# A change to a kernel

A Trainium2 kernel in raw Bass. Each change is traced through the code before it is run; then its result is given, and at the end why.

## The inputs

From the reference program:

~~~python
kernel_name = 'mk_lm_tower_d2_tok_ids512_r4_0f3d0c'
~~~

The reference program's inputs, by name, type and shape:

~~~text
x: int32 [4, 512]
L0_tok_emb_table: float32 [16, 89]
L0_tok_proj_w: float32 [528, 39]
L0_tok_proj_b: float32 [39]
L0_attn_W_q: float32 [8, 128, 64]
L0_attn_W_k: float32 [8, 128, 64]
L0_attn_W_v: float32 [8, 128, 64]
L0_attn_W_o: float32 [8, 64, 128]
L0_ffn_router_w: float32 [128, 4]
L0_ffn_router_b: float32 [4]
L0_ffn_enc_w1: float32 [4, 128, 256]
L0_ffn_enc_b1: float32 [4, 256]
L0_ffn_enc_w2: float32 [4, 256, 256]
L0_ffn_enc_b2: float32 [4, 256]
L0_ffn_enc_g: float32 [4, 256]
L0_ffn_enc_beta: float32 [4, 256]
L0_ffn_attn_in_w: float32 [4, 256, 768]
L0_ffn_attn_in_b: float32 [4, 768]
L0_ffn_attn_out_w: float32 [4, 256, 256]
L0_ffn_attn_out_b: float32 [4, 256]
L0_ffn_lstm_wi_f: float32 [4, 256, 1024]
L0_ffn_lstm_wh_f: float32 [4, 256, 1024]
L0_ffn_lstm_b_f: float32 [4, 1024]
L0_ffn_lstm_wi_b: float32 [4, 256, 1024]
L0_ffn_lstm_wh_b: float32 [4, 256, 1024]
L0_ffn_lstm_b_b: float32 [4, 1024]
L0_ffn_sig_w1: float32 [4, 512, 256]
L0_ffn_sig_b1: float32 [4, 256]
L0_ffn_sig_w2: float32 [4, 256, 256]
L0_ffn_sig_b2: float32 [4, 256]
L0_ffn_tan_w1: float32 [4, 512, 256]
L0_ffn_tan_b1: float32 [4, 256]
L0_ffn_tan_w2: float32 [4, 256, 256]
L0_ffn_tan_b2: float32 [4, 256]
L0_ffn_dec_w1: float32 [4, 256, 256]
L0_ffn_dec_b1: float32 [4, 256]
L0_ffn_dec_w2: float32 [4, 256, 128]
L0_ffn_dec_b2: float32 [4, 128]
L0_ffn_dec_g: float32 [4, 128]
L0_ffn_dec_beta: float32 [4, 128]
L1_attn_A_log: float32 [64]
L1_attn_B_mat: float32 [64, 128]
L1_attn_C_mat: float32 [128, 64]
L1_attn_D_vec: float32 [128]
L1_attn_dt_w: float32 [1, 128]
L1_attn_dt_b: float32 [1]
L1_attn_gamma: float32 [128]
L1_attn_beta: float32 [128]
L1_ffn_W1: float32 [128, 128]
L1_ffn_b1: float32 [128]
L1_ffn_W2: float32 [128, 128]
L1_ffn_b2: float32 [128]
~~~

## The kernel

This version passes the check below. Parts that the changes do not touch are left out, as marked.

~~~python
import concourse.bass as bass
from concourse import mybir
from contextlib import ExitStack
import numpy as np
F32 = mybir.dt.float32
BF16 = mybir.dt.bfloat16
F32R = mybir.dt.float32r
I32 = mybir.dt.int32
ALU = mybir.AluOpType
ACT = mybir.ActivationFunctionType
AX = mybir.AxisListType
P = 128
B, S, D = 4, 512, 128
TOK = B * S
TILES = TOK // P
BT = S // P
EPS = 1e-5
VOCAB, D_EMB = 16, 89
# ... lines 19 to 22 left out
BF = B * N_FRAMES
AH, ADK = 8, 64
E, DM, NH, DH = 4, 256, 16, 16
KH = DM // P
G4 = 4 * DM
NST = 64
def columns(*widths):
    at, out = 0, {}
# ... lines 31 to 35 left out
ATT, ATT_W = columns(("aow", KH * DM), ("wi", 2 * KH * G4))
POST, POST_W = columns(("sw1", 2 * KH * DM), ("tw1", 2 * KH * DM), ("sw2", KH * DM), ("tw2", KH * DM),
                       ("dw1", KH * DM), ("dw2", KH * D))
COLS = {n: KH * i for i, n in enumerate(("eb1", "eg", "ebeta", "qb", "kb", "aob", "sb1", "tb1", "sb2", "tb2", "db1"))}
BLOCKS = G4 // P
COLS["lb"] = KH * len(COLS)
COLS_W = COLS["lb"] + 2 * BLOCKS
# ... lines 43 to 61 left out
class Core:
    def __init__(self, nc, ctx):
        self.nc, self.ctx = nc, ctx
        self.bank = [ctx.enter_context(nc.psum_tensor(f"bank{i}", [P, 512], F32)) for i in range(8)]
        self.h = self.sb(ctx, "h", [P, TILES, D])
        self.xn = self.sb(ctx, "xn", [P, TILES, D])
        self.xT = self.sb(ctx, "xT", [P, TOK])
        self.ident = self.sb(ctx, "ident", [P, P])
        self.route = self.sb(ctx, "route", [P, TILES, E])
    def sb(self, ctx, name, shape, dt=F32):
        return ctx.enter_context(self.nc.sbuf_tensor(name, shape, dt))
    def sems(self, tag, names):
        made = [self.stage.enter_context(self.nc.semaphore(f"{tag}_{n}")) for n in names.split()]
        self.made += made
        return made
# ... lines 77 to 81 left out
def embed(core, d):
    nc = core.nc
    half = BF // 2 * VOCAB
    with ExitStack() as ctx:
# ... lines 86 to 100 left out
        bias = core.sb(ctx, "bias", [1, D])
        up = core.sb(ctx, "up", [BF, TOK])
        ones = core.sb(ctx, "ones", [1, P])
        loaded, zeroed, placed, cast, hot, dft_done, squared, summed, mag_ready, enc_done, enc_ready, h_done, h_kept = \
# ... lines 105 to 215 left out
def causal_attention(core, d):
# ... lines 217 to 223 left out
    with ExitStack() as ctx:
# ... lines 225 to 254 left out
        with nc.Block() as block:
# ... lines 256 to 265 left out
            def _(pe):
# ... lines 267 to 278 left out
                def score(u):
# ... lines 280 to 283 left out
                    lo, hi = qt * P, (qt + 1) * P
# ... lines 285 to 294 left out
                def turn(pair, piece):
# ... lines 296 to 306 left out
                    for head in range(2):
                        for kt in range(BT):
# ... lines 309 to 311 left out
                            for qt in range(kt, BT):
                                lo = at + (qt - kt) * P
# ... lines 314 to 316 left out
                def values(pair):
# ... lines 318 to 320 left out
                    for kt in (0, 1, 3, 2):
# ... lines 322 to 328 left out
                        for head in range(2):
                            piece, at = turned_at(head, kt)
# ... lines 331 to 421 left out
            def _(act):
# ... lines 423 to 426 left out
                def exponent(u):
                    pair, qt = divmod(u, BT)
                    for head in range(2):
# ... lines 430 to 432 left out
                        nc.scalar.activation(p[:, pair % 2, head, qt, 0:width(qt)],
                                             bank[SCORE_BANKS[u % 2][head]][:, 0:width(qt)], ACT.Exp,
                                             bias=negmax[:, pair % 2, qt, head:head + 1],
# ... lines 436 to 510 left out
def experts_encode(core, d):
    nc, bank = core.nc, core.bank
    with ExitStack() as ctx:
        steps = E * B
        w = core.sb(ctx, "ew", [P, 2, ENC_W])
        cols = core.sb(ctx, "ecols", [P, 2, COLS_W])
# ... lines 517 to 549 left out
        with nc.Block() as block:
            @block.sync
            def _(sp):
                def load_expert(e):
                    half = e % 2
# ... lines 555 to 655 left out
            def _(dve):
                def norm(b):
                    if b % B == 0:
                        half = b // B % 2
# ... lines 660 to 662 left out
                    for pair in range(2):
                        dve.wait_ge(h2_mm, 2 * b + pair + 1)
                        nc.vector.tensor_tensor(h2[:, b % 2, 2 * pair:2 * pair + 2],
                                                bank[2 + pair][:].rearrange("p (t n) -> p t n", t=2), rows[:, b // B % 2, 0],
                                                ALU.add).then_inc(h2_kept, 1)
# ... lines 668 to 674 left out
                    nc.vector.tensor_scalar(var[:], mv[:, :, 1], EPS, None, ALU.add).then_inc(var_done, 1)
# ... lines 676 to 678 left out
                    for t in range(BT):
                        nc.vector.tensor_scalar(hn[:, b % 2, t], h2[:, b % 2, t], mv[:, t, 0:1], rstd[:, t:t + 1],
                                                ALU.subtract, ALU.mult).then_inc(normed, 1)
# ... lines 682 to 687 left out
                def last_parts(b):
                    for side in (1, 0):
                        dve.wait_ge(part2[side], b + 1)
                        nc.vector.tensor_tensor(parts[:, b % 2, side, 2], rest[:, side], parts[:, b % 2, side, 1],
                                                ALU.subtract).then_inc(part3[side], 1)
                norm(0)
                for b in range(steps):
                    for c in range(KH):
# ... lines 696 to 698 left out
                        nc.vector.tensor_scalar(qk[:, 1, c], bank[6 + c][:], col(b, "kb", c), None,
                                                ALU.add).then_inc(k_kept, 1)
# ... lines 701 to 708 left out
                    for pair in range(2):
                        dve.wait_ge(v_mm, 2 * b + pair + 1)
                        nc.vector.tensor_tensor(
                            vx[:, b % 2, 2 * pair:2 * pair + 2, :, 0:DH].rearrange("p t h r -> p (t h) r"),
                            bank[4 + pair][:].rearrange("p (t r) -> p t r", r=DH),
                            rows[:, b // B % 2, 1].rearrange("p t (h r) -> p (t h) r", r=DH), ALU.add).then_inc(v_kept, 1)
# ... lines 715 to 719 left out
            def _(act):
# ... lines 721 to 742 left out
                for b in range(steps):
# ... lines 744 to 746 left out
                    for k in range(KH):
                        nc.scalar.activation(hT[:, b % 2, k], bank[4 + k][:], ACT.Identity, scale=col(b, "eg", k),
                                             bias=col(b, "ebeta", k)).then_inc(hT_kept, 1)
# ... lines 750 to 756 left out
                    for c in range(KH):
# ... lines 758 to 760 left out
                        nc.scalar.activation(qk[:, 0, c], bank[6 + c][:], ACT.Identity, scale=float(DH) ** -0.5,
                                             bias=qbs[:, b // B % 2, c:c + 1]).then_inc(q_kept, 1)
# ... lines 763 to 767 left out
ZX_STEPS = 16
SLABS = E * B
PARTS = 3
PIECES, PIECE = 2 * (E // 2) * KH, 2 * G4
SHARE = 512
SHARES = PIECES * PIECE // SHARE
SHARES_IN = 3
def experts_attend(core, d):
    nc, bank = core.nc, core.bank
    core.zs_first = core.sb(core.ctx, "lzsfirst", [P, S // ZX_STEPS, BLOCKS, ZX_STEPS])
# ... lines 778 to 790 stand in the diff
        vx = core.sb(ctx, "bvx", [P, 2, BT, NH, DH + 1])
        pT = core.parts[:, 0:RING_END].bitcast(F32).rearrange("p (r t s) -> p r t s", r=RING, t=BT)
# ... lines 793 to 796 left out
        o = core.zx_first[:, 1].rearrange("p g n t -> p (g n t)").rearrange("p (c s) -> p c s", c=4)
        inv = core.sb(ctx, "binv", [P, BT, NH])
# ... lines 799 to 809 stand in the diff
                  "oturned inverted on onturned oTkept amm akept zmm zkept")
        qk_in = core.sems("ba", "qkin0 qkin1")
        vx_in = core.sems("ba", "vxin0 vxin1")
# ... lines 813 to 818 stand in the diff
        SPLIT_AT, SPLIT_SLABS = 12, -(-SHARES // SHARES_IN)
        PRODUCTS_IN_STEP = (1, 2, 1, 2, 1, 2, 1, 2, 1, 2, 1)
        LAST_STEP = HEADS + 6
        LATE_BANKS = (7, 5, 0, 1)
        def products_of(j):
# ... lines 824 to 827 left out
            first = sum(PRODUCTS_IN_STEP[:at])
            return slab, first, first + PRODUCTS_IN_STEP[at]
        def turned_in(j):
            slab = (j - TURN_AT) // NH - 1
            return (slab, (j - TURN_AT) % NH) if 0 <= slab < SLABS - 1 else (slab, -1)
        def product_bank(slab, n):
            return bank[LATE_BANKS[n % len(LATE_BANKS)] if slab == SLABS - 1 else 7]
        def turn_bank(slab, n):
            return bank[(2, 3, 4, 7)[n] if slab == SLABS - 1 else 7]
        def project_bank(slab, n):
            return bank[(4, 7)[n] if slab == SLABS - 1 else 7]
        with nc.Block() as block:
            @block.sync
            def _(sp):
                def load_heads(slab, half):
                    heads = slice(half * NH // 2, (half + 1) * NH // 2)
                    for side, dst in ((0, qp), (1, kp)):
                        for n, pair in enumerate(PAIRS):
                            src = d["qk"][slab, side, pair[side]].rearrange("(h r) n -> r h n", r=DH)
                            sp.dma_start(dst[n * DH:(n + 1) * DH, heads], src[:, heads]).then_inc(qk_in[half], 16)
                def load_values(slab):
                    sp.dma_start(vx[:, slab % 2].rearrange("p t h r -> p (t h r)"), d["vx"][slab]
                                 ).then_inc(vx_in[slab % 2], 16)
                def load_out_weights(e):
# ... lines 852 to 864 stand in the diff
                    first = group * SHARES_IN
                    n = min(SHARES_IN, SHARES - first)
                    sp.dma_start(wh[:, 0:n].rearrange("p n c -> p (n c)"),
                                 d["wh"][:, first * SHARE:(first + n) * SHARE]).then_inc(wh_in, 16)
                def store_shares(group):
# ... lines 870 to 900 stand in the diff
                        load_heads(slab, 1)
                    if slab == SLABS:
                        sp.wait_ge(scored_t, BT * NH * SLABS)
                        load_parts(RING_END, PIECES * PARTS * PIECE)
# ... lines 905 to 915 stand in the diff
                        load_values(slab + 1)
                        sp.wait_ge(scored_t, BT * NH * slab + BT * NH // 2)
# ... lines 918 to 921 left out
                        load_shares(slab)
                    if 0 < slab < SLABS:
# ... lines 924 to 945 stand in the diff
                    h = j % NH
                    if qt == 0 and h % (NH // 2) == 0:
# ... lines 948 to 980 left out
                def turn_values(slab, qt):
                    if qt == 0:
                        pe.wait_ge(o_kept, 4 * (slab + 1))
                        if slab > 0:
                            pe.wait_ge(z_kept, NH * slab)
# ... lines 986 to 1000 left out
                def project(slab, m):
# ... lines 1002 to 1005 left out
                    elif slab < SLABS - 1:
                        pe.wait_ge(a_kept, KH * slab + m)
                    for k in range(KH):
                        at = ATT["aow"] + k * DM + m * P
                        last = nc.tensor.matmul(project_bank(slab, m)[:], w[:, at:at + P], oT[:, k], start=k == 0,
                                                stop=k == KH - 1)
                    last.then_inc(a_mm, 1)
                def product(slab, n, k):
                    way, block = divmod(n, BLOCKS)
                    if k == 0:
                        held = len(LATE_BANKS) if slab == SLABS - 1 else 1
                        if n == 0:
                            pe.wait_ge(a_kept, KH * (slab + 1))
# ... lines 1019 to 1028 stand in the diff
                for j in range(LAST_STEP):
                    slab, at = turned_in(j)
                    made, first, end = products_of(j)
                    if j < HEADS:
                        score(j, 0)
                        score(j, 1)
                    if 2 <= j < HEADS + 2:
# ... lines 1036 to 1039 left out
                    elif at == 2:
# ... lines 1041 to 1079 left out
            def _(dve):
# ... lines 1081 to 1095 left out
                                            inv[:, qt].unsqueeze(2).broadcast_to([P, NH, DH]), ALU.mult).then_inc(on_done, 1)
                def keep_product(slab, n):
                    way, block = divmod(n, BLOCKS)
# ... lines 1099 to 1109 stand in the diff
                for j in range(LAST_STEP + 1):
                    slab, at = turned_in(j)
                    earlier, first_before, end_before = products_of(j - 1)
                    made, first, end = products_of(j)
                    if end_before > first_before + 1:
                        keep_product(earlier, end_before - 1)
                    if at == 1:
                        divide(slab, 0)
                    elif at == 2:
# ... lines 1119 to 1124 stand in the diff
                    if at == 1:
                        divide(slab, 1)
                    elif at == 2:
# ... lines 1128 to 1136 stand in the diff
            def _(pool):
                def split(j):
                    negated = negmax[:, j % NH]
# ... lines 1140 to 1147 left out
                    nc.gpsimd.tensor_tensor(rest[:], negated, parts[0], ALU.subtract).then_inc(rested, 1)
                    pool.wait_ge(rested, j + 1)
                    nc.gpsimd.tensor_copy(parts[1], rest[:]).then_inc(part2, 1)
                    pool.wait_ge(part2, j + 1)
                    nc.gpsimd.tensor_tensor(parts[2], rest[:], parts[1], ALU.subtract).then_inc(part3, 1)
# ... lines 1153 to 1163 stand in the diff
                        nc.gpsimd.tensor_copy(part_of[0], share).then_inc(wh_step, 1)
                    elif phase == 1:
                        nc.gpsimd.tensor_tensor(share, share, part_of[0], ALU.subtract).then_inc(wh_step, 1)
                    elif phase == 2:
# ... lines 1168 to 1175 stand in the diff
                        split_weights(k)
            @block.scalar
            def _(act):
# ... lines 1179 to 1193 left out
                def keep_divided(slab, k):
                    act.wait_ge(on_turned, KH * slab + k + 1)
                    if k == 0 and slab > 0:
                        act.wait_ge(a_mm, KH * slab)
                    nc.scalar.activation(oT[:, k], turn_bank(slab, k)[:], ACT.Copy).then_inc(oT_kept, 1)
                def keep_projected(slab, m):
                    act.wait_ge(a_mm, KH * slab + m + 1)
                    if m == 0 and slab > 0:
# ... lines 1202 to 1209 stand in the diff
                        keep_values((j - 10) // 4)
                    if at == 4:
                        keep_divided(slab, 1)
                    elif at == 5:
                        keep_projected(slab, 1)
                    if 2 <= j < HEADS + 2:
# ... lines 1216 to 1219 left out
                    elif at == 4:
                        keep_projected(slab, 0)
                    if 2 <= j < HEADS + 2:
# ... lines 1223 to 1228 left out
                for m in range(KH):
                    keep_projected(SLABS - 1, m)
# ... lines 1231 to 1236 left out
HS_STEPS = 32
TURN = 2 * HS_STEPS
def recurrence(core, d):
    nc, bank = core.nc, core.bank
    chains = len(CHAINS)
# ... lines 1242 to 1248 stand in the diff
        z = core.sb(ctx, "lz", [P, chains, 4, UNITS])
        gate = core.sb(ctx, "lgate", [P, chains, 3, UNITS])
        gc = core.sb(ctx, "lgc", [P, chains, 2, UNITS])
# ... lines 1252 to 1257 left out
        def part_of_state(x, m):
            at = x * 2 * KH * 4 * ROWS_OF_8 + m * ROWS_OF_8
            return bass.AP(state[:].tensor, at, [[width, P], [4 * ROWS_OF_8, KH], [KH * 4 * ROWS_OF_8 + B, 2], [1, B]])
        def top_of_state(x, m):
            at = 2 * (x * 2 * KH * 4 * ROWS_OF_8 + m * ROWS_OF_8) + 1
            return bass.AP(whole.tensor, at, [[2 * width, P], [8 * ROWS_OF_8, KH], [2 * (KH * 4 * ROWS_OF_8 + B), 2], [2, B]])
        def units(a):
            return a.rearrange("p (k e b) -> p k e b", k=KH, e=2)
        def four(name):
            return core.sems("ls", " ".join(f"{name}{x}" for x in range(chains)))
        (made, turned, paired, summed, gated, multiplied, celled, tanhed, stated, rest1, ready, placed) = (
            four(n) for n in ("made", "turned", "paired", "summed", "gated", "multiplied", "celled", "tanhed", "stated", "rest1",
# ... lines 1270 to 1276 stand in the diff
        mem = core.xT[:].rearrange("p (k s) -> p k s", k=4)
# ... lines 1278 to 1286 stand in the diff
                         hs[:, way, buf].rearrange("p k g t -> p (k g) t")).then_inc(signal, 16)
        def load_first_states(sp, way):
            lo = (0, HS_STEPS)[way]
            sp.wait_ge(hs_out[way][0], 16 * (S // TURN) + 1)
            sp.dma_start(mem[:, 2 * way:2 * way + 2, lo:lo + S - HS_STEPS],
                         d["hs"][way, :, 0, 0, :, lo:lo + S - HS_STEPS].rearrange("k p t -> p k t")
                         ).then_inc(core.mem_first, 16)
        with nc.Block() as block:
# ... lines 1295 to 1311 left out
            def _(dve):
                def turn_products(x, t):
                    dve.wait_ge(made[x], t + 1)
                    nc.vector.transpose(tz[:, x].rearrange("p (n w) -> p n w", w=SLOT)[:, :, 0:32],
                                        bank[x][:, 0:256].rearrange("p (n c) -> p n c", n=BLOCKS)).then_inc(turned[x], 1)
                def sum_pairs(x, t):
# ... lines 1318 to 1320 left out
                    nc.vector.tensor_tensor(half[:, x], rows[:, 1:3], rows[:, 3:5], ALU.add).then_inc(paired[x], 1)
                def sum_halves(x, t):
                    dve.wait_ge(paired[x], t + 1)
                    nc.vector.tensor_tensor(z[:, x].rearrange("p g u -> p (g u)"),
                                            half[:, x, 0].rearrange("p n r -> p (n r)"),
                                            half[:, x, 1].rearrange("p n r -> p (n r)"), ALU.add).then_inc(summed[x], 1)
# ... lines 1327 to 1329 left out
                def cell(x, t):
                    dve.wait_ge(multiplied[x], t + 2)
                    nc.vector.tensor_tensor(gc[:, x, 1], prod[:, x, 0], prod[:, x, 1], ALU.add).then_inc(celled[x], 1)
# ... lines 1333 to 1375 left out
            def _(pool):
                nc.gpsimd.memset(state[:], 0.0).then_inc(zeroed, 1)
                pool.wait_ge(zeroed, 1)
                for x in range(2):
                    pool.sem_inc(ready[x], 1)
                for tile in (gate, gc, tc, prod):
                    nc.gpsimd.memset(tile[:], 0.0).then_inc(zeroed, 1)
                pool.wait_ge(zeroed, 5)
# ... lines 1384 to 1392 left out
                for way in range(2):
                    for buf in range(2):
                        pool.sem_inc(hs_out[way][buf], 1)
# ... lines 1396 to 1401 left out
                def place_input(x, i):
                    way, g = CHAINS[x]
                    at = i % ZX_STEPS if way == 0 else ZX_STEPS - 1 - i % ZX_STEPS
                    rows = tz[:, x].rearrange("p (n w) -> p n w", n=BLOCKS)[:, :, 32:32 + ROWS_OF_8]
                    nc.gpsimd.tensor_copy(rows, zx[i // ZX_STEPS % 2][:, way, 8 * g:8 * g + 8, :, at].rearrange(
                        "p r n -> p n r")).then_inc(placed[x], 1)
                for t in range(S):
# ... lines 1409 to 1415 stand in the diff
                        keep_state(x, (t - 1) % TURN)
                        place_input(x, t)
# ... lines 1418 to 1427 left out
            def _(sp):
# ... lines 1429 to 1432 left out
                def store_and_load(turn, more):
                    for c in range(TURN // ZX_STEPS):
                        for way in range(2):
                            if more or c < 2:
                                both(way, TURN * turn + ZX_STEPS * (c + 1))
                                load_zx(sp, way, TURN // ZX_STEPS * turn + (c + 2), c % 2)
                            if not more and c == 2:
                                load_first_states(sp, way)
                            if c % 2 == 1:
                                both(way, TURN * turn + ZX_STEPS * (c + 1) + 1)
                                store_hs(sp, way, 2 * turn + c // 2, c // 2,
                                         hs_out[way][c // 2] if more or c == 1 else core.hs_last)
                sp.wait_ge(core.z_last, 2 * 16)
                for way in range(2):
# ... lines 1447 to 1452 stand in the diff
                for way in range(2):
# ... lines 1454 to 1459 stand in the diff
    nc, bank = core.nc, core.bank
    STEPS = E * B
    Y_BANK = 2
    HALVES = B // 2
    IN, OWN, OUT = range(3)
    HIGH, LOW = range(2)
    PRODUCTS = ((HIGH, HIGH), (HIGH, LOW), (LOW, HIGH))
    SPLIT_W = POST["dw2"]
    SPLIT = 512
# ... lines 1469 to 1472 left out
    with ExitStack() as ctx:
# ... lines 1474 to 1476 left out
        cols = core.sb(ctx, "ccols", [P, 2, COLS_W])
# ... lines 1478 to 1526 left out
        (tail_in, masked, wide_ready, a_exp, a_ready, dtu_mm, sig_done, dt_done, da_done, dbu_done, scanned, beta_added,
         y2_mm, normed_beside, centred, h2_done, hb_done, mixed1, acted, mixed2, finished, stored) = core.sems(
            "tl", "in masked wide aexp aready dtumm sig dt da dbu scanned betaadded ymm beside centred h2 hb mix1 acted mix2 "
                  "finished stored")
        n_stats, n_mv, n_var, n_std, n_rstd, n_shift, n_normed, n_turned, n_kept = (
            core.sems("tl", f"{n}0 {n}1 {n}2") for n in ("nstats", "nmv", "nvar", "nstd", "nrstd", "nshift", "normed",
                                                         "turned", "kept"))
        (hid_mm, hid_kept, gate_mm, gate_kept, product, d1_mm, d1_kept, y_mm,
         y_kept, weighted, stats_done, mv_done, var_done, std_done, rstd_done, normed, gained, shifted, summed
         ) = core.sems(
            "ea", "hidmm hidkept gatemm gatekept product d1mm d1kept ymm ykept weighted "
                  "stats mv var std rstd normed gained shifted summed")
        (mem_in, mem_high, mem_low, sw_high, sw_low, tw_high, tw_low, rest_high, rest_low, hid_high, hid_low, g_high,
         g_low) = core.sems("ea", "memin memhigh memlow swhigh swlow twhigh twlow resthigh restlow hidhigh hidlow ghigh "
                                  "glow")
        sw_in, tw_in, rest_in = core.sems("ea", "sw tw rest")
        dw2_in, vectors_in = (core.sems("ea", f"{n}0 {n}1") for n in ("dw2", "vec"))
# ... lines 1544 to 1551 left out
        with nc.Block() as block:
            @block.sync
            def _(sp):
# ... lines 1555 to 1566 left out
                def load_weights(e, lo, hi, signal, split, per_expert):
                    sp.wait_ge(split, per_expert * e)
                    sp.dma_start(w[:, lo:hi], d["w_after"][e, :, lo:hi]).then_inc(signal, 16)
# ... lines 1570 to 1601 left out
            def _(pool):
                def rest_of_states(s):
                    for k in range(4):
                        high, low = (mem_parts[:, s % 2, part, k] for part in (HIGH, LOW))
                        pool.wait_ge(mem_high, 4 * s + k + 1)
                        nc.gpsimd.tensor_tensor(low, memT[:, k], high, ALU.subtract).then_inc(mem_low, 1)
                def split_columns(at, high_done, low_done, n):
                    high, low = (parts[:, part, at:at + SPLIT] for part in (HIGH, LOW))
# ... lines 1610 to 1654 left out
            def _(pe):
# ... lines 1656 to 1744 left out
                def steps_and_inputs(b):
                    half = slice(b % 2 * NST, (b % 2 + 1) * NST)
# ... lines 1747 to 1767 left out
                def read_states(b):
                    half = slice(b % 2 * NST, (b % 2 + 1) * NST)
# ... lines 1770 to 1811 left out
            def _(act):
# ... lines 1813 to 1835 left out
                def normalise(b):
                    act.wait_ge(n_shift[OUT], b + 1 if b < BESIDE else b)
                    for t in range(b * BT, (b + 1) * BT):
                        nc.scalar.activation(core.xn[:, t], h2[:, t], ACT.Identity, scale=norm_rstd[:, OUT, t:t + 1],
                                             bias=shift[:, t:t + 1]).then_inc(n_normed[OUT], 1)
# ... lines 1841 to 1850 left out
                for s in range(STEPS):
                    if s % B == 0:
                        act.wait_ge(vectors_in[s // B % 2], 32 * (s // B // 2 + 1))
                    for m in range(4):
                        bias = col(s, ("sb1", "tb1")[m // 2], m % 2)
# ... lines 1856 to 1866 left out
                    for m in range(4):
                        act.wait_ge(gate_mm, 4 * s + m + 1)
                        nc.scalar.activation(gt[:, m], bank[(m + 2) % 4][:], (ACT.Sigmoid, ACT.Tanh)[m // 2],
                                             bias=col(s, ("sb2", "tb2")[m // 2], m % 2)).then_inc(gate_kept, 1)
# ... lines 1871 to 1909 left out
            def _(dve):
# ... lines 1911 to 2017 left out
                def split_first_weights(e):
# ... lines 2019 to 2023 left out
                    for n in range(2):
                        at = POST["sw1"] + n * SPLIT
                        high, low = (parts[:, part, at:at + SPLIT] for part in (HIGH, LOW))
# ... lines 2027 to 2093 left out
                for t in range(BESIDE * BT, (BESIDE + 1) * BT):
                    nc.vector.tensor_scalar(core.xn[:, t], h2[:, t], norm_mv[:, OUT, t, 0:1], norm_rstd[:, OUT, t:t + 1],
                                            ALU.subtract, ALU.mult).then_inc(normed_beside, 1)
                for b in range(B):
                    finish(b)
def pack(x, **w):
# ... lines 2100 to 2110 left out
    def cols(a):
# ... lines 2112 to 2152 left out
    wh = n.stack([permute_gates(spread(ff["lstm_wh_" + c])) for c in "fb"])
    wh = wh.reshape(2, E // 2, 2, KH, P, BLOCKS, 4, 32)
# ... lines 2155 to 2168 left out
def build(nc, d):
    with ExitStack() as ctx:
        core = Core(nc, ctx)
        d["zx"] = nc.dram_tensor("zx", (2, E, B, P, S * BLOCKS), F32, kind="Internal").ap()
# ... lines 2173 to 2178 stand in the diff
PHASES = [
    embed,
    lambda core, d: layer_norm(core, "ln0"),
# ... lines 2182 to 2201 left out
~~~

## The check

Each version is built for the chip and then run in the instruction-level simulator with its race detector on. The run must end, and the outputs must be finite and agree with the reference within bounds. A version can fail by a data race, a semaphore race, a deadlock, NaN or inf, wrong values, a read of memory that it has not written, or a refusal by the build. The simulator fills memory that was never written with NaN and refuses most reads of bytes that still belong to an earlier tile.

## Change 1, to the kernel above

~~~diff
--- before.py
+++ after.py
@@ -778,13 +778,16 @@
     core.lstm = core.ctx.enter_context(ExitStack())
     core.parts = core.sb(core.lstm, "lparts", [P, PIECES * PARTS * PIECE], BF16)
     core.zx_first = core.sb(core.lstm, "lzxfirst", [P, 2, SLABS, BLOCKS, ZX_STEPS])
-    core.zx_second = core.sb(core.lstm, "lzxsecond", [P, 2, SLABS, BLOCKS, ZX_STEPS])
     core.z_last = core.lstm.enter_context(nc.semaphore("ls_zlast"))
     parts_in, zx_first_in = core.sems("ba", "partsin zxfirst")
     RING_END = RING * BT * S * 2
     with ExitStack() as ctx:
-        w = core.sb(ctx, "bw", [P, ATT_W - KH * G4])
-        wi = (core.zx_first[:, 0].rearrange("p g n t -> p (g n t)"), w[:, ATT["wi"]:])
+        early = core.zx_first[:, 0].rearrange("p g n t -> p (g n t)")
+        w = early[:, 0:ATT["wi"]]
+        wh = early[:, ATT["wi"]:ATT["wi"] + SHARES_IN * SHARE].rearrange("p (i c) -> p i c", i=SHARES_IN)
+        wi = core.h[:].rearrange("p t d -> p (t d)")
+        wi_parts = core.sb(ctx, "bwiparts", [P, 2, 2, KH * G4], F32R)
+        a_parts = core.sb(ctx, "baparts", [P, 2, KH, S], F32R)
         cols = core.sb(ctx, "bcols", [P, COLS_W])
         qp, kp = (core.parts[0:KROWS + 3, RING_END + n * NH * S:RING_END + (n + 1) * NH * S].rearrange(
             "p (h s) -> p h s", h=NH) for n in range(2))
@@ -799,11 +802,14 @@
         on = core.xn[:, 0:BT * NH * DH // D].rearrange("p t d -> p (t d)").rearrange(
             "p (t h r) -> p t h r", t=BT, h=NH)
         oT = core.xT[:, 0:KH * S].rearrange("p (k n) -> p k n", k=KH)
-        aT = core.xT[:, KH * S:2 * KH * S].rearrange("p (k n) -> p k n", k=KH)
-        zs = (core.zs_first, core.zx_second[:].rearrange("p w g n t -> p (w g) n t"))
-        wh = core.sb(ctx, "bwh", [P, SHARES_IN, SHARE])
-        wh_parts = core.sb(ctx, "bwhparts", [P, SHARES_IN, PARTS, SHARE], BF16)
-        wh_in, wh_step, wh_out = core.sems("ba", "whin whstep whout")
+        zs = core.zs_first[:].rearrange("p c n t -> p (c n t)").rearrange(
+            "p (h c n t) -> p h c n t", h=2, n=BLOCKS // 2, t=ZX_STEPS)
+        wh_last = core.sb(ctx, "bwhlast", [P, SHARE], BF16)
+        wh_parts = [half.bitcast(BF16)[:, n * SHARE:(n + 1) * SHARE] for half in (
+            core.xn[:, TILES // 2:TILES].rearrange("p t d -> p (t d)"), core.xT[:, KH * S:2 * KH * S])
+            for n in range(4)] + [wh_last[:]]
+        wh_in, wh_step, wh_out, h_out, a_high = core.sems("ba", "whin whstep whout hout ahigh")
+        wi_high, wi_low = (core.sems("ba", f"{n}0 {n}1") for n in ("wihigh", "wilow"))
         (zeroed, scored, maxed, part1, part2, part3, rested, rows_mm, rows_kept, scored_t, exped, valued,
          o_kept, o_turned, inverted, on_done, on_turned, oT_kept, a_mm, a_kept, z_mm, z_kept) = core.sems(
             "ba", "zeroed scored maxed part1 part2 part3 rested rowsmm rowskept scoredt exped valued okept "
@@ -813,6 +819,10 @@
         z_stored = core.sems("ba", "zstored0 zstored1")
         out_w_in, cols_in = core.sems("ba", "outw cols")
         wi_in = core.sems("ba", "wi0 wi1")
+        HIGH, LOW = range(2)
+        PASSES = ((HIGH, HIGH), (HIGH, LOW), (LOW, HIGH))
+        WI_SHARES = KH * G4 // SHARE
+        SPLIT_WI = (2, 8)
         HEADS = SLABS * NH
         HEADS_IN = 2 * len(PAIRS) * 16
         TURN_AT, PRODUCTS_AT = 6, 11
@@ -852,13 +862,21 @@
                     sp.dma_start(w[:, 0:ATT["wi"]], d["w_attend"][e, :, 0:ATT["wi"]]).then_inc(out_w_in, 16)
                 def load_in_weights(e, way):
                     lo, hi = (ATT["wi"] + (way + n) * KH * G4 for n in range(2))
-                    sp.dma_start(wi[way], d["w_attend"][e, :, lo:hi]).then_inc(wi_in[way], 16)
+                    if way == 1:
+                        sp.wait_ge(wi_low[0], WI_SHARES * (e + 1))
+                    elif e > 0:
+                        sp.wait_ge(wi_low[1], WI_SHARES * e)
+                    else:
+                        sp.wait_ge(h_out, 16)
+                    sp.dma_start(wi, d["w_attend"][e, :, lo:hi]).then_inc(wi_in[way], 16)
                 def load_columns(e):
                     sp.dma_start(cols[:], d["cols"][e]).then_inc(cols_in, 16)
-                def store_products(slab, way):
-                    sp.wait_ge(z_kept, NH * slab + BLOCKS * (way + 1))
-                    sp.dma_start(d["zx"][way, slab // B, slab % B], zs[way][:].rearrange("p c n t -> p (c n t)")
-                                 ).then_inc(core.z_last if slab == SLABS - 1 else z_stored[way], 16)
+                def store_products(slab, quarter):
+                    way, half = divmod(quarter, 2)
+                    sp.wait_ge(z_kept, NH * slab + 4 * (quarter + 1))
+                    sp.dma_start(d["zx"][way, slab // B, slab % B, :, half * S * BLOCKS // 2:(half + 1) * S * BLOCKS // 2],
+                                 zs[:, half].rearrange("p c n t -> p (c n t)")
+                                 ).then_inc(core.z_last if slab == SLABS - 1 and way == 1 else z_stored[half], 16)
                 def share(i):
                     return i // (PIECE // SHARE), i % (PIECE // SHARE)
                 def load_shares(group):
@@ -870,31 +888,34 @@
                     for i in range(group * SHARES_IN, min((group + 1) * SHARES_IN, SHARES)):
                         piece, at = share(i)
                         sp.wait_ge(wh_step, 4 * (i + 1))
-                        sp.dma_start(d["wh_parts"].rearrange("p (i n q c) -> p i n q c", i=PIECES, n=PARTS, c=SHARE)[:, piece, :, at],
-                                     wh_parts[:, i % SHARES_IN]).then_inc(wh_out, 16)
+                        for n in range(PARTS):
+                            sp.dma_start(d["wh_parts"].rearrange("p (i n q c) -> p i n q c", i=PIECES, n=PARTS,
+                                                                 c=SHARE)[:, piece, n, at],
+                                         wh_parts[PARTS * (i % SHARES_IN) + n]).then_inc(wh_out, 16)
                 def load_parts(lo, hi):
                     sp.dma_start(core.parts[:, lo:hi], d["wh_parts"][:, lo:hi]).then_inc(parts_in, 16)
                 def load_first_products(way):
                     chunk = (0, S // ZX_STEPS - 1)[way]
-                    at = chunk * ZX_STEPS * BLOCKS
-                    sp.wait_ge(z_stored[way], 16 * (SLABS - 1))
-                    for e in range(E):
-                        blocks = min(B, SLABS - 1 - e * B)
-                        sp.dma_start(core.zx_first[:, way, e * B:e * B + blocks].rearrange("p g n t -> p g (n t)"),
-                                     d["zx"][way, e, 0:blocks, :, at:at + ZX_STEPS * BLOCKS].rearrange("b p n -> p b n")
-                                     ).then_inc(zx_first_in, 16)
-                def copy_first_products(way):
-                    chunk = (0, S // ZX_STEPS - 1)[way]
-                    sp.wait_ge(z_kept, NH * (SLABS - 1) + BLOCKS * (way + 1))
-                    sp.dma_start(core.zx_first[:, way, SLABS - 1].rearrange("p n t -> p (n t)"),
-                                 zs[way][:, chunk].rearrange("p n t -> p (n t)")).then_inc(zx_first_in, 16)
+                    for half in range(2):
+                        at = half * S * BLOCKS // 2 + chunk * ZX_STEPS * BLOCKS // 2
+                        sp.wait_ge(z_stored[half], 16 * (2 * SLABS - 1 - way))
+                        for e in range(E):
+                            blocks = min(B, SLABS - way - e * B)
+                            sp.dma_start(core.zx_first[:, way, e * B:e * B + blocks, 4 * half:4 * half + 4
+                                                       ].rearrange("p g n t -> p g (n t)"),
+                                         d["zx"][way, e, 0:blocks, :, at:at + ZX_STEPS * BLOCKS // 2
+                                                 ].rearrange("b p n -> p b n")).then_inc(zx_first_in, 16)
+                def copy_first_products(half):
+                    sp.wait_ge(z_kept, NH * (SLABS - 1) + BLOCKS + 4 * (half + 1))
+                    sp.dma_start(core.zx_first[:, 1, SLABS - 1, 4 * half:4 * half + 4].rearrange("p n t -> p (n t)"),
+                                 zs[:, half, S // ZX_STEPS - 1].rearrange("p n t -> p (n t)")).then_inc(zx_first_in, 16)
+                sp.dma_start(d["h_kept"], core.h[:].rearrange("p t d -> p (t d)")).then_inc(h_out, 16)
                 load_heads(0, 0)
                 load_values(0)
                 load_heads(0, 1)
                 load_out_weights(0)
                 load_columns(0)
-                for way in range(2):
-                    load_in_weights(0, way)
+                load_in_weights(0, 0)
                 for slab in range(SLABS + 1):
                     if 0 < slab < SLABS:
                         sp.wait_ge(scored_t, BT * NH * slab)
@@ -905,11 +926,14 @@
                         sp.wait_ge(valued, NH * SLABS - BT)
                         load_parts(0, RING_END // 2)
                     if slab >= 2:
-                        store_products(slab - 2, 1)
                         if (slab - 2) % B == B - 1 and slab < SLABS:
-                            sp.wait_ge(z_mm, NH * (slab - 1))
                             load_in_weights((slab - 1) // B, 1)
+                        for quarter in (2, 3):
+                            store_products(slab - 2, quarter)
+                        if (slab - 2) % B == B - 1 and slab < SLABS:
                             load_columns((slab - 1) // B)
+                    if slab == 1:
+                        load_in_weights(0, 1)
                     if slab < SLABS - 1:
                         if slab > 0:
                             sp.wait_ge(valued, NH * slab)
@@ -924,22 +948,23 @@
                         if slab % B == 0 and slab < SLABS:
                             sp.wait_ge(a_mm, KH * slab)
                             load_out_weights(slab // B)
-                        store_products(slab - 1, 0)
                         if slab % B == 0 and slab < SLABS:
-                            sp.wait_ge(z_mm, NH * (slab - 1) + BLOCKS)
                             load_in_weights(slab // B, 0)
+                        for quarter in range(2):
+                            store_products(slab - 1, quarter)
                 sp.wait_ge(valued, NH * SLABS)
                 load_parts(RING_END // 2, RING_END)
                 sp.wait_ge(o_turned, BT * SLABS)
                 load_first_products(1)
-                sp.wait_ge(z_mm, NH * (SLABS - 1) + BLOCKS)
+                sp.wait_ge(a_mm, KH * SLABS)
+                for quarter in range(2):
+                    store_products(SLABS - 1, quarter)
                 load_first_products(0)
-                for way in range(2):
-                    copy_first_products(way)
-                for way in range(2):
-                    store_products(SLABS - 1, way)
+                for half in range(2):
+                    copy_first_products(half)
+                    store_products(SLABS - 1, 2 + half)
                 sp.wait_ge(parts_in, 3 * 16)
-                sp.wait_ge(zx_first_in, 2 * (E + 1) * 16)
+                sp.wait_ge(zx_first_in, 2 * (2 * E + 1) * 16)
             @block.tensor
             def _(pe):
                 def score(j, qt):
@@ -1019,10 +1044,12 @@
                         elif n >= held:
                             pe.wait_ge(z_kept, NH * slab + n - held + 1)
                         if block == 0 and slab % B == 0:
-                            pe.wait_ge(wi_in[way], 16 * (slab // B + 1))
+                            pe.wait_ge(wi_low[way], WI_SHARES * (slab // B + 1))
                     at = k * G4 + block * P
-                    last = nc.tensor.matmul(product_bank(slab, n)[:], wi[way][:, at:at + P], aT[:, k], start=k == 0,
-                                            stop=k == KH - 1)
+                    for of_w, of_a in PASSES:
+                        last = nc.tensor.matmul(product_bank(slab, n)[:], wi_parts[:, way, of_w, at:at + P],
+                                                a_parts[:, of_a, k], start=k == 0 and (of_w, of_a) == PASSES[0],
+                                                stop=k == KH - 1 and (of_w, of_a) == PASSES[-1])
                     if k == KH - 1:
                         last.then_inc(z_mm, 1)
                 pe.wait_ge(zeroed, 3)
@@ -1099,11 +1126,21 @@
                     dve.wait_ge(z_mm, NH * slab + n + 1)
                     if n == 0 and slab % B == 0:
                         dve.wait_ge(cols_in, 16 * (slab // B + 1))
-                    if block == 0 and slab > 0:
-                        dve.wait_ge(z_stored[way], 16 * slab)
-                    nc.vector.tensor_scalar(zs[way][:, :, block],
+                    quarter, piece = divmod(n, 4)
+                    if piece == 0 and 2 * slab + way > 0:
+                        dve.wait_ge(z_stored[quarter % 2], 16 * (2 * slab + way))
+                    nc.vector.tensor_scalar(zs[:, quarter % 2, :, piece],
                                             product_bank(slab, n)[:].rearrange("p (c t) -> p c t", t=ZX_STEPS),
                                             cols[:, COLS["lb"] + n:COLS["lb"] + n + 1], None, ALU.add).then_inc(z_kept, 1)
+                def rest_of_projected(slab, m):
+                    dve.wait_ge(a_high, KH * slab + m + 1)
+                    dve.wait_ge(a_mm, KH * slab + m + 1)
+                    if m == 0 and slab % B == 0:
+                        dve.wait_ge(cols_in, 16 * (slab // B + 1))
+                    nc.vector.scalar_tensor_tensor(
+                        out=a_parts[:, LOW, m], in0=project_bank(slab, m)[:],
+                        scalar=cols[:, COLS["aob"] + m:COLS["aob"] + m + 1], in1=a_parts[:, HIGH, m], op0=ALU.add,
+                        op1=ALU.subtract).then_inc(a_kept, 1)
                 nc.vector.memset(kp[KROWS:KROWS + 3], 1.0).then_inc(zeroed, 1)
                 nc.vector.tensor_copy(ident16[:], core.ident[:]).then_inc(zeroed, 1)
                 nc.vector.memset(bank[6][:], 0.0).then_inc(zeroed, 1)
@@ -1119,6 +1156,9 @@
                         divide(slab, 2)
                     if j < HEADS:
                         largest(j, 0)
+                    if at == 5:
+                        rest_of_projected(slab, 1)
+                    if j < HEADS:
                         largest(j, 1)
                     if end > first:
                         keep_product(made, first)
@@ -1128,9 +1168,14 @@
                         divide(slab, 3)
                     if j < HEADS:
                         largest(j, 2)
+                    if at == 4:
+                        rest_of_projected(slab, 0)
+                    if j < HEADS:
                         largest(j, 3)
                 for qt in range(BT):
                     divide(SLABS - 1, qt)
+                for m in range(KH):
+                    rest_of_projected(SLABS - 1, m)
                 for n in range(NH):
                     keep_product(SLABS - 1, n)
             @block.gpsimd
@@ -1153,11 +1198,11 @@
                 def split_weights(k):
                     i, phase = divmod(k, 4)
                     share = wh[:, i % SHARES_IN]
-                    part_of = [wh_parts[:, i % SHARES_IN, n] for n in range(PARTS)]
+                    part_of = wh_parts[PARTS * (i % SHARES_IN):PARTS * (i % SHARES_IN + 1)]
                     if k % (4 * SHARES_IN) == 0:
                         pool.wait_ge(wh_in, 16 * (i // SHARES_IN + 1))
                         if i > 0:
-                            pool.wait_ge(wh_out, 16 * i)
+                            pool.wait_ge(wh_out, 16 * PARTS * i)
                     if k > 0:
                         pool.wait_ge(wh_step, k)
                     if phase == 0:
@@ -1168,8 +1213,27 @@
                         nc.gpsimd.tensor_copy(part_of[1], share).then_inc(wh_step, 1)
                     else:
                         nc.gpsimd.tensor_tensor(part_of[2], share, part_of[1], ALU.subtract).then_inc(wh_step, 1)
+                def split_in_weights(e, way, k):
+                    n, phase = divmod(k, 2)
+                    high, low = (wi_parts[:, way, part, n * SHARE:(n + 1) * SHARE] for part in (HIGH, LOW))
+                    raw = wi[:, n * SHARE:(n + 1) * SHARE]
+                    if k == 0:
+                        pool.wait_ge(wi_in[way], 16 * (e + 1))
+                        if e > 0:
+                            pool.wait_ge(z_mm, NH * (B * e - 1) + BLOCKS * (way + 1))
+                    if phase == 0:
+                        nc.gpsimd.tensor_copy(high, raw).then_inc(wi_high[way], 1)
+                    else:
+                        pool.wait_ge(wi_high[way], WI_SHARES * e + n + 1)
+                        nc.gpsimd.tensor_tensor(low, raw, high, ALU.subtract).then_inc(wi_low[way], 1)
                 for j in range(HEADS):
                     split(j)
+                    for e in range(E):
+                        for way in range(2):
+                            k = 2 * (j - NH * (B * e + 1) - SPLIT_WI[way])
+                            if 0 <= k < 2 * WI_SHARES:
+                                split_in_weights(e, way, k)
+                                split_in_weights(e, way, k + 1)
                     group, k = divmod(j - SPLIT_AT, NH)
                     k += group * 4 * SHARES_IN
                     if group >= 0 and k < min((group + 1) * SHARES_IN, SHARES) * 4:
@@ -1202,8 +1266,8 @@
                         act.wait_ge(z_mm, NH * slab)
                     if m == 0 and slab % B == 0:
                         act.wait_ge(cols_in, 16 * (slab // B + 1))
-                    nc.scalar.activation(aT[:, m], project_bank(slab, m)[:], ACT.Identity,
-                                         bias=cols[:, COLS["aob"] + m:COLS["aob"] + m + 1]).then_inc(a_kept, 1)
+                    nc.scalar.activation(a_parts[:, HIGH, m], project_bank(slab, m)[:], ACT.Identity,
+                                         bias=cols[:, COLS["aob"] + m:COLS["aob"] + m + 1]).then_inc(a_high, 1)
                 for j in range(LAST_STEP):
                     slab, at = turned_in(j)
                     if j >= 10 and j % 4 == 2:
@@ -1242,7 +1306,7 @@
     pairs = E // 2
     with ExitStack() as ctx:
         parts = core.parts[:].rearrange("p (w g k n e q c) -> p w g k n e q c", w=2, g=pairs, k=KH, n=PARTS, e=2, q=QUARTERS)
-        zx = (core.zx_first, core.zx_second)
+        zx = (core.zx_first, core.sb(ctx, "lzxsecond", [P, 2, SLABS, BLOCKS, ZX_STEPS]))
         hs = core.sb(ctx, "lhs", [P, 2, 2, KH, E * B, HS_STEPS])
         tz = core.sb(ctx, "ltz", [P, chains, BLOCKS * SLOT])
         half = core.sb(ctx, "lhalf", [P, chains, 2, BLOCKS, ROWS_OF_8])
@@ -1270,7 +1334,7 @@
                               "ready", "placed"))
         zx_in = [core.sems("ls", "zxin00 zxin01"), core.sems("ls", "zxin10 zxin11")]
         hs_out = [core.sems("ls", "hsout00 hsout01"), core.sems("ls", "hsout10 hsout11")]
-        (zeroed,) = core.sems("ls", "zeroed")
+        zeroed, h_in = core.sems("ls", "zeroed hin")
         core.made.append(core.z_last)
         core.w_first, core.mem_first, core.mem_last, core.hs_last = (
             core.ctx.enter_context(nc.semaphore(f"ls_{n}")) for n in ("wfirst", "memfirst", "memlast", "hslast"))
@@ -1278,9 +1342,11 @@
         LAST_CHUNK = S // HS_STEPS - 1
         def load_zx(sp, way, c, buf):
             first = c * ZX_STEPS if way == 0 else c * -ZX_STEPS + (S - ZX_STEPS)
-            sp.dma_start(zx[buf][:, way].rearrange("p g n t -> p g (n t)"),
-                         d["zx"][way].rearrange("e b p n -> p (e b) n")[:, :, bass.ds(first * BLOCKS, ZX_STEPS * BLOCKS)]
-                         ).then_inc(zx_in[way][buf], 16)
+            for half in range(2):
+                at = first * (BLOCKS // 2) + half * (S * BLOCKS // 2)
+                sp.dma_start(zx[buf][:, way, :, 4 * half:4 * half + 4].rearrange("p g n t -> p g (n t)"),
+                             d["zx"][way].rearrange("e b p n -> p (e b) n")[:, :, bass.ds(at, ZX_STEPS * BLOCKS // 2)]
+                             ).then_inc(zx_in[way][buf], 16)
         def store_hs(sp, way, c, buf, signal):
             first = c * HS_STEPS if way == 0 else c * -HS_STEPS + (S - HS_STEPS)
             sp.dma_start(d["hs"][way].rearrange("k e b p t -> p (k e b) t")[:, :, bass.ds(first, HS_STEPS)],
@@ -1409,7 +1475,7 @@
                     for x, (way, g) in enumerate(CHAINS):
                         if t % ZX_STEPS == 0 and g == 0 and t > 0:
                             chunk = t // ZX_STEPS
-                            pool.wait_ge(zx_in[way][chunk % 2], 16 * ((chunk + 1) // 2))
+                            pool.wait_ge(zx_in[way][chunk % 2], 32 * ((chunk + 1) // 2))
                         if t % HS_STEPS == 1 and g == 0:
                             pool.wait_ge(hs_out[way][t // HS_STEPS % 2], 16 * (t // TURN) + 1)
                         pool.wait_ge(tanhed[x], t + 1)
@@ -1447,6 +1513,7 @@
                     load_zx(sp, way, 1, 1)
                 sp.dma_start(core.zs_first[:].rearrange("p c n t -> p (c n t)")[:, 0:POST["dw2"]],
                              d["w_after"][0, :, 0:POST["dw2"]]).then_inc(core.w_first, 16)
+                sp.dma_start(core.h[:].rearrange("p t d -> p (t d)"), d["h_kept"]).then_inc(h_in, 16)
                 with sp.Fori(0, S // TURN - 1) as turn:
                     store_and_load(turn, True)
                 store_and_load(S // TURN - 1, False)
@@ -1454,6 +1521,7 @@
                     sp.wait_ge(hs_out[way][1], 16 * (S // TURN - 1) + 1)
                 sp.wait_ge(core.mem_first, 2 * 16)
                 sp.wait_ge(core.w_first, 16)
+                sp.wait_ge(h_in, 16)
     core.lstm.close()
 TAIL_LOADS = 12
 def experts_after(core, d):
@@ -2173,6 +2241,7 @@
         d["qk"] = nc.dram_tensor("qk", (E * B + 1, 2, 3, DM, S), BF16, kind="Internal").ap()
         d["vx"] = nc.dram_tensor("vx", (E * B, P, BT * NH * (DH + 1)), F32, kind="Internal").ap()
         d["wh_parts"] = nc.dram_tensor("wh_parts", (P, PIECES * PARTS * PIECE), BF16, kind="Internal").ap()
+        d["h_kept"] = nc.dram_tensor("h_kept", (P, TILES * D), F32, kind="Internal").ap()
         d["hs"] = nc.dram_tensor("hs", (2, KH, E, B, P, S), F32, kind="Internal").ap()
         for phase in PHASES:
             core.run(phase, d)
~~~

### Trace

1. Hunks in order.
 - 778: `zx_second` leaves attend. `w` and `wh` become slices of `zx_first[:, 0]`, `wi` becomes `core.h`, and `wi_parts` and `a_parts` (F32R) are new.
 - 799: `zs` is `zs_first` in two halves. `wh_parts` is nine views over `xn`, `xT` and `wh_last`. New semaphores are `h_out`, `a_high`, `wi_high`, `wi_low`.
 - 813: `PASSES`, `WI_SHARES`, `SPLIT_WI`.
 - 852 to 945: SP loads and stores by quarter, three DMAs per share, a new load order.
 - 1019: `product` runs three passes.
 - 1099 to 1128: DVE keeps by quarter and gains `rest_of_projected`.
 - 1153, 1168: Pool waits `16 * PARTS * i` and gains `split_in_weights`.
 - 1202: ACT writes the HIGH part.
 - 1242 to 1454: recurrence allocates `lzxsecond`, uses half loads (32 per chunk), and restores `h`.
 - 2173: DRAM `h_kept`.

2. Space and shapes. Removed per partition: `zx_second` 16384, `bw` 2560*4 = 10240, `bwh` 6144, `bwhparts` 9216, which is 41984 bytes. Added: `bwiparts` 2*2*2048*4 = 32768, `baparts` 8192, `bwhlast` 1024, also 41984. Attend's total is unchanged. Recurrence allocates 16384 again, as large as what left `core.lstm`. `early` has 16*8*16 = 2048 columns: `w` takes 0:512 and `wh` 512:2048. `core.h` has 16*128 = 2048 = KH*G4. `on` covers xn tiles 0:8 and the parts take 8:16. The xT parts take columns 1024:2048, where `aT` was. Each 1024-column F32 half gives four BF16 shares, so 4+4+1 = 9 = PARTS*SHARES_IN.

3. Is `h` saved before it is overwritten, and restored? SP's first DMA is `sp.dma_start(d["h_kept"], core.h...)` with `h_out` += 16. `load_in_weights(0, 0)` does `sp.wait_ge(h_out, 16)`, so the save has landed. Recurrence loads `h` back and waits `h_in` 16 at its end. No printed line of either stage uses `core.h` otherwise; some setup lines are left out.

4. `wi` is one buffer for two ways. Way 1 waits `wi_low[0]` at 4*(e+1); way 0 of e>0 waits `wi_low[1]` at 4*e. WI_SHARES = 4, and each share's subtraction is the last reader of its raw columns, so the counts are exact. Pool orders high before low by `wi_high` at 4e+n+1. Overwriting `wi_parts` for e=1, way 0, waits z_mm 16*3+8 = 56, every way-0 product of slab 3; way 1 waits 64. PE waits `wi_low[way]` at 4*(e+1) before first use.

5. Can SP and Pool block each other here? For e=0, Pool splits way 0 at j = 18..21 and way 1 at 24..27. SP in slab 1 passes scored_t 64, issues `load_heads(1, 1)`, then waits `wi_low[0]` 4, which comes at Pool's j=21. Heads 16..23 come from the earlier half load and the later heads were just issued, so Pool reaches j=21. For e=1, way 0 is issued in iteration 4 and split at j = 82..85; slab 3's n=7 is made at j=80. Way 1 is issued in iteration 5 after `load_heads(5, 1)`, and Pool needs it at j=88. Slab 4's first product is at j=91. No cycle shows.

6. `zs` quarters. For slab 0, n=8: quarter 2, DVE waits z_stored[0] >= 16, which is quarter 0's store. SP issues that in iteration 1 after z_kept 4, and Pool's shares of group 0 finish at j=23. n=8 is made at j = 16+11+5 = 32. For slab 7, n=0 waits 16*14: seven earlier slabs, two stores each. For slab 15, n=0 waits 480, supplied up to there by iteration 16's quarter 2 of slab 14. n=8 waits 496, supplied by `store_products(SLABS - 1, quarter)` placed ahead of `load_first_products(0)`. That placement keeps the last slab from hanging.

7. First-product loads. Way 1 waits 16*(32-2) = 480 with three blocks for the last expert; the copies supply slab 15. Way 0 waits 496, and z_stored[half] gets 15*2+1 = 31 increments, equal. `zx_first_in` gets 16+2 = 18 DMAs, and 2*(2*4+1) = 18. `z_last` gets two DMAs (quarters 2 and 3 of slab 15), matching 2*16. Offsets agree between store and load: half*2048 + chunk*64, width 64. Writing `zx_first[:, 0]` destroys `w` and `wh`: `a_mm` 32 covers `w`, and `store_shares`' waits on `wh_step` up to 128 cover `wh` on the same SP stream. `o` is covered by `o_turned`.

8. The projection. ACT writes HIGH from the bank and raises `a_high`; DVE waits `a_high`, reads the bank, and writes LOW as (psum + aob) - high. The PSUM page of the Trainium skill makes two engines on one bank and quadrant at once a collision. Here `a_high` orders ACT before DVE, and PE reuses bank 7 only after `a_kept`, now raised by DVE. For the last slab banks 4 and 7 differ. `scalar_tensor_tensor` has one PSUM tensor input, which is legal on VectorE. HIGH is overwritten after z_mm NH*slab, and LOW follows transitively.

9. Could DVE stall in `rest_of_projected`? At at==5 it stands between largest 0 and 1. ACT's `keep_projected(slab, 1)` is early in that step, and PE's project(slab, 1) needs `a_kept` from the at==4 step. If PE placed that projection after score(j, 3), and that score waited on largest(j, 1), a cycle would form. PE's placing lines are left out; the printed ones do not show such an order.

10. The three-pass product. `start` is true only for k=0 and (HIGH, HIGH), `stop` only for k=1 and (LOW, HIGH): six matmuls, one group, one bank, both operands F32R. Leaving out LOW*LOW is a negligible error. `product` waits a_kept KH*(slab+1), covering both parts.

11. Columns. `load_columns` for slab 4e+1 follows quarter 3's wait z_kept NH*4e, so the keeps have finished. ACT and DVE readers of `aob` precede those products. Both wait `cols_in` at m=0 of the next expert.

12. Share stores. 3 DMAs of 16 per share, and Pool waits 48*i at a group's start (i=3: 144 = nine DMAs). Indices `[:, piece, n, at]` give [P, 512]. No printed line waits for the last group's stores before `load_parts`; four SP lines are left out, so nothing is claimed there.

13. Recurrence. Each chunk raises `zx_in` by 32, and Pool waits 32*((chunk+1)//2): chunk 1 wants 32 on buffer 1, chunk 2 wants 32 on buffer 0. `lzxsecond` is filled by `load_zx(sp, way, 1, 1)` before chunk 1 is read. `zs_first` is overwritten after `z_last` 32, with the way-0 stores and copies already waited in attend.

14. Weighing. Every printed count and overlay agrees. The residual risks are the unseen PE order in step 9 and unseen users of `h` or the upper `xn`. The riskiest new access is loading `wi` over `core.h`, closed by `sp.wait_ge(h_out, 16)` and the `wi_low` waits. The forecast is a pass.

Verdict before the run: it passes the check (chance of passing: 79 in 100).

### Result

The version passed the check. It also gave the right result on a Trainium2 chip.

## Why change 1 passed

A near version deadlocked:

~~~text
DeadlockException: Deadlock detected!
simulate(): machine quiescent with 8 timeline(s) still parked — deadlock:
  Core 0: PL waits for SP, SP waits for PL.
  The program has branches, so an instruction said to be still to come may never run.
  Core 0: PL is stuck at I-19364 (TensorCopy, kernel.py:1225): ba_wi1 (Sem234) is 0 and must be >= 16. SP I-5525 (DMACopy, kernel.py:871) would add 16, but SP is stuck at it; 3 more instructions would add to it.
[cut]
~~~

From that version to this one:

~~~diff
--- before.py
+++ after.py
@@ -1231,7 +1231,8 @@
                     for e in range(E):
                         for way in range(2):
-                            k = j - NH * (B * e + 1) - (SPLIT_WI[way] if e > 0 else SPLIT_WI[way] - NH // 2)
+                            k = 2 * (j - NH * (B * e + 1) - SPLIT_WI[way])
                             if 0 <= k < 2 * WI_SHARES:
                                 split_in_weights(e, way, k)
+                                split_in_weights(e, way, k + 1)
                     group, k = divmod(j - SPLIT_AT, NH)
                     k += group * 4 * SHARES_IN
~~~

`wi` is one buffer for both ways, so the raw weights of way 1 may land only after way 0 is fully split. SP's way-1 load does `sp.wait_ge(wi_low[0], WI_SHARES * (e + 1))`, and Pool alone raises `wi_low[0]`. Pool issues in program order, so the order of its splits decides whether the two queues can meet. This rule comes from the code.

With `k = 2 * (j - NH * (B * e + 1) - SPLIT_WI[way])` and the call for `k + 1`, expert 0's way 0 is split at j = 18..21 and way 1 at 24..27. `wi_low[0]` reaches 4 at j = 21, before Pool waits `wi_in[1]` at 24.

The near version did one phase per head: way 0 at j = 10..17, way 1 at 16..23. At j = 16 Pool issues way 0's k = 6, then way 1's k = 0, with `wi_low[0]` still 3; the fourth increment is its own k = 7 at j = 17. The message matches: PL I-19364 needs `ba_wi1` >= 16 and finds 0, and SP I-5525 would add it but is stuck. That SP is held by `wi_low[0]` is read from the code; the message does not print it. Expert 1's overlap there, from j = 88, is not run.

The trace in hindsight. Step 5 decided it: it placed the splits at j = 18..21 and 24..27 and put SP's wait for `wi_low[0]` 4 at Pool's j = 21, the very wait whose cycle stopped the near version. Step 4 gave the counts behind it.

Step 9 left open PE's place for the projection, which rests on left-out lines, and step 12 the last share stores before `load_parts`. The product step numbers in steps 5 and 6 rest on `products_of`, partly left out. The pass shows that no deadlock or race was met there in the simulator, and the chip run gave the right result.

To carry over. When two loads are made to share one buffer and the second waits for an in-order engine to finish the first, list that engine's steps by number and check that its last use of the first load precedes its first wait for the second.
